# A change to a kernel

A Trainium2 kernel in raw Bass. Each change is traced through the code before it is run; then its result is given, and at the end why.

## The inputs

From the reference program:

~~~python
kernel_name = 'mk_gnn_preln_d1_gnn_r8_954763'
_drawn_inputs = setup_inputs
def setup_inputs(seed: int=0):
    np.random.seed(seed)
    _w = jnp.asarray
    def _rec_inputs():
        import jax
        import jax.numpy as jnp
        _gk = jax.random.key(seed)
        x = -0.000202 + 1 * jax.random.normal(jax.random.fold_in(_gk, 1), (12500, 128), jnp.float32)
        src = jax.random.randint(jax.random.fold_in(_gk, 2), (400000,), 0, 12500, jnp.int32)
        dst = jax.random.randint(jax.random.fold_in(_gk, 3), (400000,), 0, 12500, jnp.int32)
        _o = jnp.argsort(dst, stable=True)
        src = src[_o]
        dst = dst[_o]
        return (x, src, dst)
    x, src, dst = _rec_inputs()
    def _L0_gnn_setup():
        import jax, jax.numpy as jnp
        import numpy as np
        N_NODES = 6250
        N_EDGES = 100000
        DIM = 128
        BN_EPS = 1e-05
        key = jax.random.key(seed)
        ks = jax.random.split(key, 12)
        d = DIM
        s = 1.0 / np.sqrt(d)
        x = jax.random.normal(ks[0], (N_NODES, d), dtype=jnp.float32)
        edge_index = jax.random.randint(ks[1], (2, N_EDGES), 0, N_NODES, dtype=jnp.int64)
        W_msg = jax.random.uniform(ks[2], (d, d), jnp.float32, -s, s)
        b_msg = jax.random.uniform(ks[3], (d,), jnp.float32, -s, s)
        sa = 1.0 / np.sqrt(2 * d)
        W_att = jax.random.uniform(ks[4], (2 * d, 1), jnp.float32, -sa, sa)
        b_att = jax.random.uniform(ks[5], (1,), jnp.float32, -sa, sa)
        W_ih = jax.random.uniform(ks[6], (3 * d, d), jnp.float32, -s, s)
        b_ih = jax.random.uniform(ks[7], (3 * d,), jnp.float32, -s, s)
        W_hh = jax.random.uniform(ks[8], (3 * d, d), jnp.float32, -s, s)
        b_hh = jax.random.uniform(ks[9], (3 * d,), jnp.float32, -s, s)
        gamma = jnp.ones((d,), jnp.float32)
        beta = jnp.zeros((d,), jnp.float32)
        return {'x': x, 'edge_index': edge_index, 'W_msg': W_msg, 'b_msg': b_msg, 'W_att': W_att, 'b_att': b_att, 'W_ih': W_ih, 'b_ih': b_ih, 'W_hh': W_hh, 'b_hh': b_hh, 'gamma': gamma, 'beta': beta}
    _L0_gnn_all = _L0_gnn_setup()
    _L0_gnn_in = {k: v for k, v in _L0_gnn_all.items() if k in ('W_msg', 'b_msg', 'W_att', 'b_att', 'W_ih', 'b_ih', 'W_hh', 'b_hh', 'gamma', 'beta')}
    del _L0_gnn_all
    return {'x': x, 'src': src, 'dst': dst, 'L0_gnn_W_msg': _L0_gnn_in['W_msg'], 'L0_gnn_b_msg': _L0_gnn_in['b_msg'], 'L0_gnn_W_att': _L0_gnn_in['W_att'], 'L0_gnn_b_att': _L0_gnn_in['b_att'], 'L0_gnn_W_ih': _L0_gnn_in['W_ih'], 'L0_gnn_b_ih': _L0_gnn_in['b_ih'], 'L0_gnn_W_hh': _L0_gnn_in['W_hh'], 'L0_gnn_b_hh': _L0_gnn_in['b_hh'], 'L0_gnn_gamma': _L0_gnn_in['gamma'], 'L0_gnn_beta': _L0_gnn_in['beta']}
def setup_inputs(seed=0):
    import zlib
    import numpy as np
    out = dict(_drawn_inputs(seed))
    spreads = {'L0_gnn_gamma': (1.0, 0.2), 'L0_gnn_beta': (0.0, 0.1)}
    factors = {'L0_gnn_b_ih': 4.688, 'L0_gnn_b_hh': 4.889}
    for name, (base, spread) in spreads.items():
        noise = np.random.default_rng([zlib.crc32(name.encode()), seed]).standard_normal(out[name].shape)
        drawn = base * np.exp(spread * noise) if base else spread * noise
        out[name] = jnp.asarray(drawn.astype(out[name].dtype))
    for name, factor in factors.items():
        out[name] = (out[name] * factor).astype(out[name].dtype)
    return out
~~~

## The kernel

This version passes the check below. Parts that the changes do not touch are left out, as marked.

~~~python
from contextlib import ExitStack
import concourse.bass as bass
from concourse import mybir
F32 = mybir.dt.float32
I32 = mybir.dt.int32
U32 = mybir.dt.uint32
ALU = mybir.AluOpType
ACT = mybir.ActivationFunctionType
# ... lines 9 to 15 stand in the diff
EPS = 1e-5
BOUNDED = "node ids and counts of blocks: 0 to the number of nodes by their definition"
def up(n, m):
# ... lines 19 to 24 stand in the diff
    return (turn, b - k) if b >= k else (turn - 1, b - k + PER_TURN)
def wait_reuse(engine, semaphore, times):
    if not (isinstance(times, int) and times == 0):
        engine.wait_ge(semaphore, times)
def gnn_program(nc, x, src, dst, W_msg, b_msg, W_att, b_att, W_ih, b_ih, W_hh, b_hh, gamma, beta, out):
    NODES, D = x.shape
    EDGES = src.shape[0]
    assert D == P and EDGES % P == 0
    TILES = EDGES // P
    ROWS = next(r for r in range(P, 0, -1) if TILES % r == 0)
    COLS = TILES // ROWS
    STEPS = up(TILES, SLOTS)
    TURNS = STEPS // SLOTS
    EXTRA = up((NODES - 1) // P, SLOTS)
# ... lines 39 to 45 stand in the diff
    LAST = NODES - (CHUNKS - 1) * CHUNK
    FULL_TURNS = (CHUNKS - 1) // PER_TURN
# ... lines 48 to 53 stand in the diff
    ex_starts_dram = nc.dram_tensor("extra_starts", (EXTRA, 1), I32, kind="Internal").ap()
    def width_of(c):
        return LAST if isinstance(c, int) and c == CHUNKS - 1 else CHUNK
    with ExitStack() as ctx:
        def sb(name, shape, dt=F32):
            return ctx.enter_context(nc.sbuf_tensor(name, shape, dt))
        def sem(name):
            return ctx.enter_context(nc.semaphore(name))
        def sems(name, n):
            return [sem(f"{name}{i}") for i in range(n)]
        ident = sb("ident", [P, P])
        ones = sb("ones", [P, P])
        before = sb("before", [P, P])
        lane = sb("lane", [P, P])
        lane_p = sb("lane_p", [P, 1])
        eps = sb("eps", [P, 1])
        w_table = sb("w_table", [P, ROW])
        w_att_dst = sb("w_att_dst", [P, 1])
        w_att_dst_wide = sb("w_att_dst_wide", [P, P])
# ... lines 73 to 80 left out
        src_cols = sb("src_cols", [P, STEPS + EXTRA + SLOTS])
        dst_cols = sb("dst_cols", [P, STEPS + EXTRA])
# ... lines 83 to 85 left out
        dst_score = region[:, 0:PAD]
# ... lines 87 to 103 left out
        xbuf = sb("xbuf", [P, 4, TPC, P])
        zbuf = sb("zbuf", [P, 2, TPC, P])
        hbuf = sb("hbuf", [P, 2, CHUNK])
        rows_out = sb("rows_out", [P, 2, TPC, ROW])
        stats = sb("stats", [P, 2, TPC, 6])
        mv = sb("mv", [P, 2, TPC, 2])
        std = sb("std", [P, 2, TPC])
        rstd = sb("rstd", [P, 2, TPC])
        edge_int = sb("edge_int", [ROWS, 4, 2, P], I32)
# ... lines 113 to 120 stand in the diff
        t_blk = sb("t_blk", [P, P])
        n_blk = sb("n_blk", [P, P])
        bn_all = sb("bn_all", [P, BLOCKS, 6])
        bn_mv = sb("bn_mv", [P, 2])
        bn = sb("bn", [P, 4])
# ... lines 126 to 134 stand in the diff
        firsts_loaded = sem("firsts_loaded")
        records_loaded = sem("records_loaded")
        consts_made = sem("consts_made")
        waits_passed = sem("waits_passed")
        wide_made = sem("wide_made")
# ... lines 140 to 146 left out
        x_loaded = sems("x_loaded", 4)
        edges_loaded = sems("edges_loaded", 4)
        stats_done = sems("stats_done", 2)
# ... lines 150 to 156 stand in the diff
        score_summed = sem("score_summed")
        rows_done = sems("rows_done", 2)
        score_done = sem("score_done")
        table_stored = sems("table_stored", 2)
        h_stored = sems("h_stored", 2)
        edges_made = sems("edges_made", 2)
# ... lines 163 to 174 stand in the diff
        ex_counts_summed = sem("ex_counts_summed")
        ex_idx_made = sem("ex_idx_made")
# ... lines 177 to 182 left out
        ex_idx_first = sem("ex_idx_first")
# ... lines 184 to 190 left out
        n_done = sem("n_done")
        d_done = sem("d_done")
# ... lines 193 to 199 stand in the diff
        y_turned = sems("y_turned", 2)
        o_done = sems("o_done", 4)
        o_stored = sems("o_stored", 4)
        def record(turn, engine):
            _, values = nc.values_load_multi_w_load_instructions(
                records[0:1, bass.ds(turn, 1), 0:SLOTS + 1].rearrange("o t r -> o (t r)"), engines=[engine],
                min_val=0, max_val=NODES, skip_runtime_bounds_check_because=BOUNDED)
            return values
# ... lines 208 to 214 left out
        block = ctx.enter_context(nc.Block())
        @block.sync
# ... lines 217 to 223 stand in the diff
                else:
                    for j, n in tiles_of(LAST):
                        sp.dma_start(xbuf[0:n, b, j, :], x[c * CHUNK + j * P:c * CHUNK + j * P + n, :]
                                     ).then_inc(x_loaded[b], 16)
            def load_edges(turn, b):
                c = PER_TURN * turn + b
                done = uses(turn, b, 2) - 1
                wait_reuse(sp, edges_made[b % 2], max(done, 0) if isinstance(turn, int) else done)
# ... lines 232 to 234 left out
            def store_h(turn, b):
                c = PER_TURN * turn + b
                sp.wait_ge(h_done[b % 2], uses(turn, b, 2) + 1)
                sp.dma_start(hT_dram[:, bass.ds(c * CHUNK, width_of(c))], hbuf[:, b % 2, 0:width_of(c)]
                             ).then_inc(h_stored[b % 2], 16)
            def store_rows(turn, b):
                c = PER_TURN * turn + b
                sp.wait_ge(rows_done[b % 2], uses(turn, b, 2) + 1)
                if width_of(c) == CHUNK:
                    sp.dma_start(table[bass.ds(c * CHUNK, CHUNK), :].rearrange("(t p) d -> p t d", p=P),
                                 rows_out[:, b % 2, :, :]).then_inc(table_stored[b % 2], 16)
                else:
                    for j, n in tiles_of(LAST):
                        sp.dma_start(table[c * CHUNK + j * P:c * CHUNK + j * P + n, :],
                                     rows_out[0:n, b % 2, j, :]).then_inc(table_stored[b % 2], 16)
# ... lines 250 to 264 stand in the diff
                    load_edges(0, b)
            sp.dma_start(w_table[:, 0:D], W_msg).then_inc(table_consts, 16)
            sp.dma_start(w_table[:, D:ROW], W_att[0:D, :]).then_inc(table_consts, 16)
            sp.dma_start(w_att_dst[:, :], W_att[D:2 * D, :]).then_inc(table_consts, 16)
# ... lines 269 to 275 left out
            whole = TILES // SLOTS
# ... lines 277 to 290 left out
            for g in range(3):
                sp.dma_start(b_gates[:, g:g + 1], b_ih[g * P:(g + 1) * P].rearrange("(d o) -> d o", o=1)
                             ).then_inc(gru_consts, 16)
                sp.dma_start(b_gates[:, 3 + g:4 + g], b_hh[g * P:(g + 1) * P].rearrange("(d o) -> d o", o=1)
# ... lines 295 to 301 stand in the diff
                sp.wait_ge(ex_made, 1)
# ... lines 303 to 306 left out
            sp.wait_ge(h_stored[0], 16 * (CHUNKS // 2 + 1))
            sp.wait_ge(h_stored[1], 16 * (CHUNKS // 2))
# ... lines 309 to 331 left out
        def _(pool):
# ... lines 333 to 335 left out
            nc.gpsimd.iota(lane[:, :], [[1, P]], base=0, channel_multiplier=0,
                           allow_small_or_imprecise_dtypes=True).then_inc(consts_made, 1)
            nc.gpsimd.iota(lane_p[:, :], [[0, 1]], base=0, channel_multiplier=1,
                           allow_small_or_imprecise_dtypes=True).then_inc(consts_made, 1)
            pool.wait_ge(consts_made, 5)
            nc.gpsimd.affine_select(out=ident[:, :], in_=ones[:, :], compare_op=ALU.is_equal, fill=0.0, base=0,
                                    pattern=[[1, P]], channel_multiplier=-1).then_inc(consts_made, 1)
            nc.gpsimd.affine_select(out=before[:, :], in_=ones[:, :], compare_op=ALU.is_gt, fill=0.0, base=0,
                                    pattern=[[1, P]], channel_multiplier=-1).then_inc(consts_made, 1)
# ... lines 345 to 365 stand in the diff
                    row_ring[:, j, :], None, table,
                    bass.IndirectOffsetOnAxis(ap=idx_ring[:, j:j + 1], axis=0)).then_inc(gathered[j], 16)
# ... lines 368 to 380 stand in the diff
            pool.wait_ge(more_totalled, 2)
            with any_extra(pool, ENGINE.Pool):
                pool.wait_ge(ex_idx_made, 1)
                for i, edges in enumerate((src, dst)):
# ... lines 385 to 391 stand in the diff
        def _(act):
            def iteration(turn, b):
# ... lines 394 to 423 stand in the diff
                        for a in range(c * CHUNK, PAD, P):
                            last = nc.scalar.mul(agg[:, a:min(a + P, PAD)], ones[:, 0:min(P, PAD - a)], 0.0)
                        last.then_inc(agg_zeroed, 1)
            act.wait_ge(consts_made, 10)
            act.wait_ge(table_consts, 16 * 5)
            for b in range(PER_TURN):
                iteration(0, b)
# ... lines 431 to 451 stand in the diff
                                     ).then_inc(r_done, 1)
                nc.scalar.activation(z_blk[:, 0:w], ps[:, 7, Z_SUM][:, 0:w], ACT.Sigmoid, bias=b_rz[:, 1:2]
                                     ).then_inc(z_gate_done, 1)
            def gru_n(c, w):
                act.wait_ge(u_done, c + 1)
                nc.scalar.activation(n_blk[:, 0:w], t_blk[:, 0:w], ACT.Tanh, bias=b_gates[:, 2:3]).then_inc(n_done, 1)
# ... lines 458 to 498 stand in the diff
            gru_rz(BLOCKS - 1, LAST_BLOCK)
            gru_n(BLOCKS - 1, LAST_BLOCK)
            act.wait_ge(bn_line, 1)
            nc.scalar.activation(bn[:, 0:1], bn_mv[:, 1:2], ACT.Sqrt, bias=eps[:, 0:1]).then_inc(bn_std, 1)
            act.wait_ge(bn_line, 5)
            def scale_step(turn, b):
# ... lines 505 to 507 left out
                nc.scalar.activation(hbuf[:, r, 0:w], agg[:, bass.ds(c * CHUNK, w)], ACT.Identity,
                                     bias=bn[:, 3:4], scale=bn[:, 2:3]).then_inc(y_done[r], 1)
# ... lines 510 to 516 left out
        def _(dve):
# ... lines 518 to 521 left out
                dve.wait_ge(dve_line, line[0])
# ... lines 523 to 538 stand in the diff
                        last = nc.vector.bn_aggr(mv[0:n, r, j, :], stats[0:n, r, j, :])
# ... lines 540 to 556 stand in the diff
                                rows_out[:, r, 2 * half:2 * half + 2, :],
                                ps[:, 2 + 2 * r + half, :].rearrange("p (t d) -> p t d", t=2)[:, :, 0:ROW],
                                b_table[:, :].unsqueeze(1).broadcast_to((P, 2, ROW)), ALU.add)
                    else:
                        for j, n in tiles_of(LAST):
# ... lines 562 to 571 stand in the diff
                                    ).then_inc(wide_made, 1)
            for b in range(1, PER_TURN):
                iteration(0, b)
# ... lines 575 to 581 stand in the diff
            link(nc.vector.tensor_scalar(more_i[:, :], more_i[:, :], P.bit_length() - 1, None, ALU.arith_shift_right))
            link(nc.vector.tensor_copy(more_f[:, :], more_i[:, :]))
            nc.vector.tensor_reduce(more_row[:, :], more_f[:, :], AX_X, ALU.add).then_inc(more_counted, 1)
# ... lines 585 to 595 left out
            nc.vector.tensor_tensor(b_rz[:, :], b_gates[:, 0:2], b_gates[:, 3:5], ALU.add).then_inc(gates_kept, 1)
            for g in range(2):
                dve.wait_ge(gates_turned, g + 1)
                nc.vector.tensor_copy(gates[:, 3 * g:3 * g + 3, :],
# ... lines 600 to 618 stand in the diff
                nc.vector.scalar_tensor_tensor(out=t_blk[:, 0:w], in0=ps[:, 7, H_N][:, 0:w], scalar=b_gates[:, 5:6],
                                               in1=r_blk[:, 0:w], op0=ALU.add, op1=ALU.mult).then_inc(t_done, 1)
# ... lines 621 to 623 left out
            def gru_new(c, w):
                dve.wait_ge(n_done, c + 1)
                dve.wait_ge(h_loaded, 16 * (c + 1))
                new = agg[:, bass.ds(c * P, w)]
                nc.vector.tensor_tensor(t_blk[:, 0:w], h_blk[:, 0:w], n_blk[:, 0:w], ALU.subtract).then_inc(d_done, 1)
                dve.wait_ge(d_done, c + 1)
                nc.vector.tensor_tensor(t_blk[:, 0:w], z_blk[:, 0:w], t_blk[:, 0:w], ALU.mult).then_inc(e_done, 1)
                dve.wait_ge(e_done, c + 1)
                nc.vector.tensor_tensor(new, n_blk[:, 0:w], t_blk[:, 0:w], ALU.add).then_inc(new_done, 1)
                dve.wait_ge(new_done, c + 1)
                nc.vector.bn_stats(bn_all[:, bass.ds(c, 1), :].rearrange("p o s -> p (o s)"), new
                                   ).then_inc(block_free, 1)
            blocks_through = dve.alloc_register("dve_blocks_through")
            dve.reg_mov(blocks_through, 0)
# ... lines 638 to 662 stand in the diff
                dve.wait_ge(prefix_summed, 1)
                link(nc.vector.tensor_copy(row_before[:, :], ps[0:ROWS, 7, 0:1]))
                link(nc.vector.tensor_scalar(more_sum[:, :], more_sum[:, :], row_before[:, 0:1], None, ALU.add))
# ... lines 666 to 717 left out
            def out_step(turn, b):
                c, r = PER_TURN * turn + b, b % 2
                dve.wait_ge(y_turned[r], uses(turn, b, 2) + 1)
                wait_reuse(dve, o_stored[b], 16 * turn)
                if width_of(c) == CHUNK:
                    last = nc.vector.tensor_tensor(xbuf[:, b, :, :], ps[:, r, :].rearrange("p (t d) -> p t d", d=D),
                                                   x_again[:, bass.ds(c * TPC, TPC), :], ALU.add)
                else:
                    for j, n in tiles_of(LAST):
# ... lines 727 to 734 stand in the diff
                for b in range(PER_TURN):
# ... lines 736 to 738 left out
        def _(pe):
# ... lines 740 to 770 stand in the diff
            for b in range(1, PER_TURN):
                iteration(0, b)
# ... lines 773 to 779 stand in the diff
            pe.wait_ge(rows_done[0], CHUNKS // 2 + 1)
            pe.wait_ge(rows_done[1], CHUNKS // 2)
# ... lines 782 to 785 left out
            for g in range(2):
                for i in range(3):
                    last = nc.tensor.transpose(ps[:, 5 + g, i * P:(i + 1) * P], gates_nat[:, 3 * g + i, :], ident[:, :])
                last.then_inc(gates_turned, 1)
            pe.wait_ge(gates_kept, 3)
            pe.wait_ge(more_totalled, 2)
# ... lines 792 to 802 stand in the diff
                pe.wait_ge(block_free, c + 1)
                a, h = agg[:, bass.ds(c * P, w)], h_blk[:, 0:w]
# ... lines 805 to 810 left out
            blocks_through = pe.alloc_register("pe_blocks_through")
# ... lines 812 to 814 left out
            with pe.Fori(1, TURNS) as turn:
                _, (complete,) = nc.values_load_multi_w_load_instructions(
                    records[0:1, bass.ds(turn, 1), READY:READY + 1].rearrange("o t r -> o (t r)"),
                    engines=[ENGINE.PE], min_val=0, max_val=NODES, skip_runtime_bounds_check_because=BOUNDED)
                for j in range(SLOTS):
# ... lines 820 to 826 stand in the diff
                pe.wait_ge(prefix_made, 1)
                nc.tensor.matmul(ps[0:ROWS, 7, 0:1], before[0:ROWS, 0:ROWS], more_sum[:, COLS - 1:COLS],
# ... lines 829 to 834 left out
                for i in range(2):
                    last = nc.tensor.transpose(ps[:, 6, i * P:i * P + EXTRA], ex_f[0:EXTRA, i, :],
# ... lines 837 to 845 left out
            def back_step(turn, b):
                c, r = PER_TURN * turn + b, b % 2
                pe.wait_ge(y_done[r], uses(turn, b, 2) + 1)
                if not isinstance(turn, int) or c >= 2:
                    t2, b2 = back(turn, b, 2)
# ... lines 851 to 878 left out
~~~

## The check

Each version is built for the chip and then run in the instruction-level simulator with its race detector on. The run must end, and the outputs must be finite and agree with the reference within bounds. A version can fail by a data race, a semaphore race, a deadlock, NaN or inf, wrong values, a read of memory that it has not written, or a refusal by the build. The simulator fills memory that was never written with NaN and refuses most reads of bytes that still belong to an earlier tile.

## Change 1, to the kernel above

~~~diff
--- before.py
+++ after.py
@@ -9,7 +9,9 @@
 AX_X = mybir.AxisListType.X
 ENGINE = mybir.EngineType
 P = 128
-SLOTS = 8
+SLOTS = 16
+RING = 4
+LAG = 2
 CHUNK = 512
 TPC = CHUNK // P
 PER_TURN = 4
@@ -19,6 +21,8 @@
     return -(-n // m) * m
 def tiles_of(width):
     return [(j, min(P, width - j * P)) for j in range(-(-width // P))]
+def earlier(turn, j, k):
+    return (j - k, turn + 1) if j >= k else (j - k + SLOTS, turn)
 def uses(turn, b, ring):
     return turn * (PER_TURN // ring) + b // ring
 def back(turn, b, k):
@@ -39,7 +43,7 @@
     EXTRA_TURNS = EXTRA // SLOTS
     assert EXTRA <= P and 0 < TILES % SLOTS
     ROW = D + 1
-    REC = 12
+    REC = SLOTS + 4
     READY = SLOTS
     PAD = NODES + P
     CHUNKS = -(-NODES // CHUNK)
@@ -48,6 +52,7 @@
     assert (CHUNKS - 1) % PER_TURN == 0 and FULL_TURNS > 1
     assert COLS == CHUNKS
     BLOCKS = -(-NODES // P)
+    X_PARTS = CHUNKS // 5
     LAST_BLOCK = NODES - (BLOCKS - 1) * P
     table = nc.dram_tensor("node_table", (NODES, ROW), F32, kind="Internal").ap()
     hT_dram = nc.dram_tensor("hT_spill", (P, NODES), F32, kind="Internal").ap()
@@ -113,8 +118,8 @@
         edge_f = sb("edge_f", [ROWS, 2, 2, P])
         idx_ring = sb("idx_ring", [P, SLOTS], U32)
         row_ring = sb("row_ring", [P, SLOTS, ROW])
-        gate_ring = sb("gate_ring", [P, SLOTS, P])
-        mask_ring = sb("mask_ring", [P, SLOTS, P])
+        gate_ring = sb("gate_ring", [P, RING, P])
+        mask_ring = sb("mask_ring", [P, RING, P])
         h_blk = sb("h_blk", [P, P])
         r_blk = sb("r_blk", [P, P])
         z_blk = sb("z_blk", [P, P])
@@ -126,9 +131,8 @@
         ps = ctx.enter_context(nc.psum_tensor("ps", [P, 8, 512], F32))
         def ps_rows(b, j):
             return ps[:, 2 + 2 * b + j // 2, (j % 2) * 256:(j % 2) * 256 + ROW]
-        BANKS = 4
         def ps_slot(j):
-            return ps[:, j % BANKS, 0:P]
+            return ps[:, j % RING, 0:P]
         R_SUM, Z_SUM, I_N, H_N = (slice(g * P, (g + 1) * P) for g in range(4))
         table_consts = sem("table_consts")
         gru_consts = sem("gru_consts")
@@ -150,7 +154,8 @@
         mv_done = sems("mv_done", 2)
         std_done = sems("std_done", 2)
         rstd_done = sems("rstd_done", 2)
-        z_done = sems("z_done", 4)
+        z_first_done = sems("z_first_done", 4)
+        z_rest_done = sems("z_rest_done", 4)
         z_turned = sems("z_turned", 2)
         h_done = sems("h_done", 2)
         rows_summed = sems("rows_summed", 2)
@@ -163,12 +168,12 @@
         edges_turned = sem("edges_turned")
         edges_kept = sem("edges_kept")
         idx_first = sem("idx_first")
-        idx_ready = sems("idx_ready", SLOTS)
+        idx_ready = sems("idx_ready", SLOTS // RING)
         gathered = sems("gathered", SLOTS)
-        gate_ready = sems("gate_ready", SLOTS)
         mask_ready = sems("mask_ready", SLOTS)
         summed = sems("summed", SLOTS)
-        added = sems("added", SLOTS)
+        gates_ready = sem("gates_ready")
+        steps_added = sem("steps_added")
         prefix_made = sem("prefix_made")
         prefix_summed = sem("prefix_summed")
         ex_counted = sem("ex_counted")
@@ -193,7 +198,7 @@
         e_done = sem("e_done")
         new_done = sem("new_done")
         agg_complete = sem("agg_complete")
-        x_back = sems("x_back", CHUNKS // 5)
+        x_back = sem("x_back")
         bn_line = sem("bn_line")
         bn_std = sem("bn_std")
         y_done = sems("y_done", 2)
@@ -217,7 +222,8 @@
         def _(sp):
             def load_x(turn, b):
                 c = PER_TURN * turn + b
-                wait_reuse(sp, z_done[b], turn)
+                wait_reuse(sp, z_first_done[b], turn)
+                wait_reuse(sp, z_rest_done[b], turn)
                 if width_of(c) == CHUNK:
                     sp.dma_start(xbuf[:, b, :, :], x[bass.ds(c * CHUNK, CHUNK), :].rearrange("(t p) d -> p t d", p=P)
                                  ).then_inc(x_loaded[b], 16)
@@ -250,15 +256,14 @@
             def iteration(turn, b):
                 c = PER_TURN * turn + b
                 known = isinstance(turn, int)
-                if not known or c + 3 < CHUNKS:
-                    ahead = (turn, b + 3) if b + 3 < PER_TURN else (turn + 1, b + 3 - PER_TURN)
-                    load_x(*ahead)
-                if not known or 0 <= c - 1 < CHUNKS:
-                    store_h(*back(turn, b, 1))
                 if not known or c + 2 < CHUNKS:
                     load_edges(*((turn, b + 2) if b + 2 < PER_TURN else (turn + 1, b + 2 - PER_TURN)))
+                if not known or c + 3 < CHUNKS:
+                    load_x(*((turn, b + 3) if b + 3 < PER_TURN else (turn + 1, b + 3 - PER_TURN)))
                 if not known or 0 <= c - 2 < CHUNKS:
-                    store_rows(*back(turn, b, 2))
+                    store_h(*back(turn, b, 2))
+                if not known or 0 <= c - 3 < CHUNKS:
+                    store_rows(*back(turn, b, 3))
             for b in range(3):
                 load_x(0, b)
                 if b < 2:
@@ -295,7 +300,7 @@
                              ).then_inc(gru_consts, 16)
             sp.dma_start(gamma_c[:, :], gamma.rearrange("(d o) -> d o", o=1)).then_inc(gru_consts, 16)
             sp.dma_start(beta_c[:, :], beta.rearrange("(d o) -> d o", o=1)).then_inc(gru_consts, 16)
-            for c in range(CHUNKS - 1 - PER_TURN, CHUNKS + 2):
+            for c in range(CHUNKS - 1 - PER_TURN, CHUNKS + 3):
                 iteration(c // PER_TURN, c % PER_TURN)
             sp.wait_ge(more_totalled, 2)
             with any_extra(sp, ENGINE.SP):
@@ -345,21 +350,31 @@
             nc.gpsimd.memset(src_cols[:, TILES:], 0.0).then_inc(consts_made, 1)
             nc.gpsimd.memset(dst_cols[:, TILES:], -1.0).then_inc(consts_made, 1)
             nc.gpsimd.memset(records[:, TURNS - 1:, :], NODES).then_inc(consts_made, 1)
-            def normalise(turn, b):
-                c = PER_TURN * turn + b
-                pool.wait_ge(rstd_done[b % 2], uses(turn, b, 2) + 1)
-                wait_reuse(pool, z_turned[b % 2], uses(turn, b, 2))
-                pool.sem_inc(waits_passed, 1)
-                for j, n in tiles_of(width_of(c)):
-                    last = nc.gpsimd.tensor_scalar(zbuf[0:n, b % 2, j, :], xbuf[0:n, b, j, :], mv[0:n, b % 2, j, 0:1],
-                                                   rstd[0:n, b % 2, j:j + 1], ALU.subtract, ALU.mult)
-                last.then_inc(z_done[b], 1)
+            def iteration(turn, b):
+                c = PER_TURN * turn + b
+                known = isinstance(turn, int)
+                if not known or c < CHUNKS:
+                    pool.wait_ge(edges_loaded[b], 32 * (turn + 1))
+                    wait_reuse(pool, edges_turned, max(c - 1, 0) if known else c - 1)
+                    pool.sem_inc(waits_passed, 1)
+                    nc.gpsimd.tensor_copy(edge_f[:, b % 2, 0, :], edge_int[:, b, 0, :])
+                    nc.gpsimd.tensor_scalar(edge_f[:, b % 2, 1, :], edge_int[:, b, 1, :], edge_int[:, b, 1, 0:1], None,
+                                            ALU.subtract).then_inc(edges_made[b % 2], 1)
+                if not known or 0 <= c - 1 < CHUNKS:
+                    t1, b1 = back(turn, b, 1)
+                    r1, n = b1 % 2, tiles_of(width_of(c - 1))[0][1]
+                    pool.wait_ge(rstd_done[r1], uses(t1, b1, 2) + 1)
+                    wait_reuse(pool, z_turned[r1], uses(t1, b1, 2))
+                    pool.sem_inc(waits_passed, 1)
+                    nc.gpsimd.tensor_scalar(zbuf[0:n, r1, 0, :], xbuf[0:n, b1, 0, :], mv[0:n, r1, 0, 0:1],
+                                            rstd[0:n, r1, 0:1], ALU.subtract, ALU.mult).then_inc(z_first_done[b1], 1)
             for b in range(PER_TURN):
-                normalise(0, b)
+                iteration(0, b)
             with pool.Fori(1, FULL_TURNS) as turn:
                 for b in range(PER_TURN):
-                    normalise(turn, b)
-            normalise(FULL_TURNS, 0)
+                    iteration(turn, b)
+            for b in range(2):
+                iteration(FULL_TURNS, b)
             last_stores = 16 * (CHUNKS // 2 + len(tiles_of(LAST)))
             def gather(j):
                 nc.gpsimd.indirect_dma_start(
@@ -368,13 +383,13 @@
             def steps(turn):
                 for j in range(SLOTS):
                     pool.wait_ge(table_stored[0], last_stores)
-                    pool.wait_ge(idx_ready[j], turn)
+                    pool.wait_ge(idx_ready[j // RING], turn)
                     pool.wait_ge(summed[j], turn)
                     gather(j)
             pool.wait_ge(table_stored[0], last_stores)
             pool.wait_ge(table_stored[1], 16 * (CHUNKS // 2))
             for j in range(SLOTS):
-                pool.wait_ge(idx_first, j + 1)
+                pool.wait_ge(idx_first, 1)
                 gather(j)
             with pool.Fori(1, TURNS) as turn:
                 steps(turn)
@@ -385,7 +400,7 @@
                     nc.gpsimd.indirect_dma_start(
                         ex_int[0:EXTRA, i, :], None, edges.rearrange("(t e) -> t e", e=P),
                         bass.IndirectOffsetOnAxis(ap=ex_idx[0:EXTRA, :], axis=0)).then_inc(ex_gathered, 16)
-                pool.wait_ge(ex_idx_first, SLOTS)
+                pool.wait_ge(ex_idx_first, 1)
                 with pool.Fori(TURNS, TURNS + EXTRA_TURNS) as turn:
                     steps(turn)
         @block.scalar
@@ -394,30 +409,33 @@
                 c = PER_TURN * turn + b
                 known = isinstance(turn, int)
                 r = b % 2
-                if not known or c < CHUNKS:
-                    n = len(tiles_of(width_of(c)))
-                    act.wait_ge(mv_done[r], uses(turn, b, 2) + 1)
-                    nc.scalar.activation(std[:, r, 0:n], mv[:, r, 0:n, 1], ACT.Sqrt, bias=eps[:, 0:1]
-                                         ).then_inc(std_done[r], 1)
                 if not known or 0 <= c - 2 < CHUNKS:
-                    d, w = c - 2, width_of(c - 2)
+                    w = width_of(c - 2)
+                    act.wait_ge(z_turned[r], uses(turn, b, 2))
+                    if not known or c >= 4:
+                        act.wait_ge(h_stored[r], 16 * (uses(turn, b, 2) - 1))
+                        act.wait_ge(rows_summed[r], uses(turn, b, 2) - 1)
+                    nc.scalar.activation(hbuf[:, r, 0:w], ps[:, r, 0:w], ACT.Relu).then_inc(h_done[r], 1)
+                if not known or 0 <= c - 3 < CHUNKS:
+                    d, w = c - 3, width_of(c - 3)
                     act.wait_ge(score_summed, d + 1)
                     nc.scalar.activation(dst_score[:, bass.ds(d * CHUNK, w)], ps[:, 6, 0:w], ACT.Identity,
                                          bias=b_att_all[:, 0:1]).then_inc(score_done, 1)
+                if not known or 0 <= c - 2 < CHUNKS:
+                    d = c - 2
                     act.wait_ge(edges_turned, d + 1)
                     for i, cols in enumerate((src_cols, dst_cols)):
                         last = nc.scalar.copy(cols[:, 0:TILES].rearrange("e (p c) -> e c p", c=COLS)[:, bass.ds(d, 1), :],
                                               ps[:, 7, i * P:i * P + ROWS].unsqueeze(1))
                     last.then_inc(edges_kept, 1)
                 if not known or c < CHUNKS:
-                    w = width_of(c)
-                    act.wait_ge(z_turned[r], uses(turn, b, 2) + 1)
+                    n = len(tiles_of(width_of(c)))
+                    act.wait_ge(mv_done[r], uses(turn, b, 2) + 1)
                     if not known or c >= 2:
-                        act.wait_ge(h_stored[r], 16 * uses(turn, b, 2))
-                        act.wait_ge(rows_summed[r], uses(turn, b, 2))
-                    nc.scalar.activation(hbuf[:, r, 0:w], ps[:, r, 0:w], ACT.Relu).then_inc(h_done[r], 1)
-                    piece = CHUNK if w == CHUNK else PAD - (CHUNKS - 1) * CHUNK
-                    if piece == CHUNK:
+                        act.wait_ge(rstd_done[r], uses(turn, b, 2))
+                    nc.scalar.activation(std[:, r, 0:n], mv[:, r, 0:n, 1], ACT.Sqrt, bias=eps[:, 0:1]
+                                         ).then_inc(std_done[r], 1)
+                    if width_of(c) == CHUNK:
                         nc.scalar.mul(agg[:, bass.ds(c * CHUNK, CHUNK)].rearrange("p (t d) -> p t d", d=P),
                                       ones[:, :].unsqueeze(1).broadcast_to((P, TPC, P)), 0.0).then_inc(agg_zeroed, 1)
                     else:
@@ -431,21 +449,23 @@
             with act.Fori(1, FULL_TURNS) as turn:
                 for b in range(PER_TURN):
                     iteration(turn, b)
-            for b in range(3):
+            for b in range(PER_TURN):
                 iteration(FULL_TURNS, b)
             nc.scalar.mul(dst_score[:, NODES:PAD], ones[:, 0:PAD - NODES], 0.0).then_inc(score_done, 1)
             act.wait_ge(edges_kept, COLS)
-            for j in range(SLOTS):
-                nc.scalar.copy(idx_ring[:, j:j + 1], src_cols[:, j:j + 1]).then_inc(idx_first, 1)
+            nc.scalar.copy(idx_ring[:, :], src_cols[:, 0:SLOTS]).then_inc(idx_first, 1)
             act.wait_ge(records_made, 1)
             act.wait_ge(score_done, CHUNKS + 1)
             def gate(turn, j, start):
                 act.wait_ge(gathered[j], 16 * (turn + 1))
-                nc.scalar.copy(idx_ring[:, j:j + 1], src_cols[:, bass.ds((turn + 1) * SLOTS + j, 1)]
-                               ).then_inc(idx_ready[j], 1)
-                wait_reuse(act, mask_ready[j], turn)
-                nc.scalar.activation(gate_ring[:, j, :], dst_score[:, bass.ds(start, P)], ACT.Sigmoid,
-                                     bias=row_ring[:, j, D:ROW]).then_inc(gate_ready[j], 1)
+                if j % RING == RING - 1:
+                    first = j + 1 - RING
+                    nc.scalar.copy(idx_ring[:, first:j + 1], src_cols[:, bass.ds((turn + 1) * SLOTS + first, RING)]
+                                   ).then_inc(idx_ready[j // RING], 1)
+                k, times = earlier(turn, j, RING)
+                wait_reuse(act, mask_ready[k], times)
+                nc.scalar.activation(gate_ring[:, j % RING, :], dst_score[:, bass.ds(start, P)], ACT.Sigmoid,
+                                     bias=row_ring[:, j, D:ROW]).then_inc(gates_ready, 1)
             def gru_rz(c, w):
                 act.wait_ge(gru_summed, c + 1)
                 nc.scalar.activation(r_blk[:, 0:w], ps[:, 7, R_SUM][:, 0:w], ACT.Sigmoid, bias=b_rz[:, 0:1]
@@ -458,41 +478,37 @@
             blocks_through = act.alloc_register("act_blocks_through")
             act.reg_mov(blocks_through, 0)
             act.wait_ge(gates_kept, 3)
-            starts = record(0, ENGINE.Activation)
-            for j in range(SLOTS):
-                gate(0, j, starts[j])
-            with act.Fori(1, TURNS) as turn:
+            with act.Fori(0, TURNS) as turn:
                 starts = record(turn, ENGINE.Activation)
                 for j in range(SLOTS):
                     gate(turn, j, starts[j])
-                    if j == 4:
+                    if j == SLOTS // 2 - 2:
                         with act.If_lt(blocks_through, starts[READY]):
                             gru_rz(act.snap(blocks_through, min_val=0, max_val=BLOCKS - 2), P)
-                    if j == 6:
+                    if j == SLOTS // 2 + 2:
                         with act.If_lt(blocks_through, starts[READY]):
                             gru_n(act.snap(blocks_through, min_val=0, max_val=BLOCKS - 2), P)
                             act.reg_add(blocks_through, blocks_through, 1)
             with any_extra(act, ENGINE.Activation):
                 act.wait_ge(ex_kept, 1)
-                for j in range(SLOTS):
-                    nc.scalar.copy(idx_ring[:, j:j + 1], src_cols[:, STEPS + j:STEPS + j + 1]).then_inc(ex_idx_first, 1)
+                nc.scalar.copy(idx_ring[:, :], src_cols[:, STEPS:STEPS + SLOTS]).then_inc(ex_idx_first, 1)
                 act.wait_ge(ex_records, 16)
                 with act.Fori(TURNS, TURNS + EXTRA_TURNS) as turn:
                     starts = record(turn, ENGINE.Activation)
                     for j in range(SLOTS):
                         gate(turn, j, starts[j])
             act.wait_ge(agg_complete, 1)
-            for k in range(len(x_back)):
+            for k in range(X_PARTS):
                 a = k * 5 * CHUNK
                 if a + 5 * CHUNK <= NODES:
                     act.dma_start(x_again[:, k * 5 * TPC:(k + 1) * 5 * TPC, :],
-                                  x[a:a + 5 * CHUNK, :].rearrange("(t p) d -> p t d", p=P)).then_inc(x_back[k], 32)
+                                  x[a:a + 5 * CHUNK, :].rearrange("(t p) d -> p t d", p=P)).then_inc(x_back, 16)
                 else:
                     whole = NODES // P
                     act.dma_start(x_again[:, k * 5 * TPC:whole, :],
-                                  x[a:whole * P, :].rearrange("(t p) d -> p t d", p=P)).then_inc(x_back[k], 16)
+                                  x[a:whole * P, :].rearrange("(t p) d -> p t d", p=P)).then_inc(x_back, 16)
                     act.dma_start(x_again[0:NODES - whole * P, whole, :], x[whole * P:NODES, :]
-                                  ).then_inc(x_back[k], 16)
+                                  ).then_inc(x_back, 16)
             with act.Fori(act.snap(blocks_through, min_val=0, max_val=BLOCKS - 2), BLOCKS - 1) as c:
                 gru_rz(c, P)
                 gru_n(c, P)
@@ -523,16 +539,15 @@
             def iteration(turn, b):
                 c = PER_TURN * turn + b
                 known = isinstance(turn, int)
-                r = b % 2
                 if not known or c < CHUNKS:
-                    tiles = tiles_of(width_of(c))
+                    tiles, r = tiles_of(width_of(c)), b % 2
                     dve.wait_ge(x_loaded[b], 16 * (turn + (1 if width_of(c) == CHUNK else len(tiles))))
                     for j, n in tiles:
                         last = nc.vector.bn_stats(stats[0:n, r, j, :], xbuf[0:n, b, j, :])
                     last.then_inc(stats_done[r], 1)
                     if not known or c >= 2:
                         t2, b2 = back(turn, b, 2)
-                        dve.wait_ge(z_done[b2], t2 + 1)
+                        dve.wait_ge(z_first_done[b2], t2 + 1)
                     dve.wait_ge(stats_done[r], uses(turn, b, 2) + 1)
                     dve.sem_inc(waits_passed, 1)
                     for j, n in tiles:
@@ -540,17 +555,24 @@
                     last.then_inc(mv_done[r], 1)
                 if not known or 0 <= c - 1 < CHUNKS:
                     t1, b1 = back(turn, b, 1)
-                    r1 = b1 % 2
-                    dve.wait_ge(edges_loaded[b1], 32 * (t1 + 1))
-                    wait_reuse(dve, edges_turned, max(c - 2, 0) if known else c - 2)
-                    nc.vector.tensor_copy(edge_f[:, r1, 0, :], edge_int[:, b1, 0, :])
-                    nc.vector.tensor_scalar(edge_f[:, r1, 1, :], edge_int[:, b1, 1, :], edge_int[:, b1, 1, 0:1], None,
-                                            ALU.subtract).then_inc(edges_made[r1], 1)
-                if not known or 0 <= c - 2 < CHUNKS:
-                    d = c - 2
-                    dve.wait_ge(rows_summed[r], uses(turn, b, 2))
+                    r1, tiles = b1 % 2, tiles_of(width_of(c - 1))
+                    dve.wait_ge(std_done[r1], uses(t1, b1, 2) + 1)
+                    nc.vector.reciprocal(rstd[:, r1, 0:len(tiles)], std[:, r1, 0:len(tiles)]
+                                         ).then_inc(rstd_done[r1], 1)
+                    dve.wait_ge(rstd_done[r1], uses(t1, b1, 2) + 1)
+                    wait_reuse(dve, z_turned[r1], uses(t1, b1, 2))
+                    dve.sem_inc(waits_passed, 1)
+                    for j, n in tiles[1:]:
+                        last = nc.vector.tensor_scalar(zbuf[0:n, r1, j, :], xbuf[0:n, b1, j, :],
+                                                       mv[0:n, r1, j, 0:1], rstd[0:n, r1, j:j + 1],
+                                                       ALU.subtract, ALU.mult)
+                    last.then_inc(z_rest_done[b1], 1)
+                if not known or 0 <= c - 3 < CHUNKS:
+                    t3, b3 = back(turn, b, 3)
+                    d, r = c - 3, b3 % 2
+                    dve.wait_ge(rows_summed[r], uses(t3, b3, 2) + 1)
                     if not known or d >= 2:
-                        dve.wait_ge(table_stored[r], 16 * (uses(turn, b, 2) - 1))
+                        dve.wait_ge(table_stored[r], 16 * uses(t3, b3, 2))
                     if width_of(d) == CHUNK:
                         for half in range(2):
                             last = nc.vector.tensor_tensor(
@@ -562,10 +584,6 @@
                             last = nc.vector.tensor_tensor(rows_out[0:n, r, j, :], ps_rows(r, j)[0:n, :],
                                                            b_table[0:n, :], ALU.add)
                     last.then_inc(rows_done[r], 1)
-                if not known or c < CHUNKS:
-                    n = len(tiles_of(width_of(c)))
-                    dve.wait_ge(std_done[r], uses(turn, b, 2) + 1)
-                    nc.vector.reciprocal(rstd[:, r, 0:n], std[:, r, 0:n]).then_inc(rstd_done[r], 1)
             iteration(0, 0)
             dve.wait_ge(table_consts, 16 * 5)
             nc.vector.tensor_scalar(w_att_dst_wide[:, :], ones[:, :], w_att_dst[:, 0:1], None, ALU.mult
@@ -575,7 +593,7 @@
             with dve.Fori(1, FULL_TURNS) as turn:
                 for b in range(PER_TURN):
                     iteration(turn, b)
-            for b in range(3):
+            for b in range(PER_TURN):
                 iteration(FULL_TURNS, b)
             dve.wait_ge(firsts_loaded, 32)
             link(nc.vector.tensor_tensor(more_i[:, :], last_i[:, :], first_i[:, :], ALU.subtract))
@@ -600,19 +618,17 @@
                                       ps[:, 5 + g, 0:3 * P].rearrange("p (g d) -> p g d", d=P)).then_inc(gates_kept, 1)
             nc.vector.memset(bn[:, 0:4], 0.0).then_inc(block_free, 1)
             def mask(turn, j):
-                dve.wait_ge(gate_ready[j], turn + 1)
-                wait_reuse(dve, summed[j], turn)
+                dve.wait_ge(gates_ready, turn * SLOTS + (j + 1))
+                k, times = earlier(turn, j, RING)
+                wait_reuse(dve, summed[k], times)
                 nc.vector.scalar_tensor_tensor(
-                    out=mask_ring[:, j, :], in0=lane[:, :], scalar=dst_cols[:, bass.ds(turn * SLOTS + j, 1)],
-                    in1=gate_ring[:, j, :], op0=ALU.is_equal, op1=ALU.mult).then_inc(mask_ready[j], 1)
+                    out=mask_ring[:, j % RING, :], in0=lane[:, :], scalar=dst_cols[:, bass.ds(turn * SLOTS + j, 1)],
+                    in1=gate_ring[:, j % RING, :], op0=ALU.is_equal, op1=ALU.mult).then_inc(mask_ready[j], 1)
             def add(turn, j, start):
                 dve.wait_ge(summed[j], turn + 1)
-                if j:
-                    dve.wait_ge(added[j - 1], turn + 1)
-                else:
-                    wait_reuse(dve, added[SLOTS - 1], turn)
+                dve.wait_ge(steps_added, turn * SLOTS + j)
                 window = agg[:, bass.ds(start, P)]
-                nc.vector.tensor_tensor(window, ps_slot(j), window, ALU.add).then_inc(added[j], 1)
+                nc.vector.tensor_tensor(window, ps_slot(j), window, ALU.add).then_inc(steps_added, 1)
             def gru_tu(c, w):
                 dve.wait_ge(r_done, c + 1)
                 dve.wait_ge(z_gate_done, c + 1)
@@ -638,25 +654,21 @@
             dve.wait_ge(agg_zeroed, CHUNKS)
             dve.wait_ge(edges_kept, COLS)
             dve.wait_ge(records_made, 1)
-            starts = record(0, ENGINE.DVE)
-            for j in range(SLOTS):
-                mask(0, j)
-                if j:
-                    add(0, j - 1, starts[j - 1])
-            add(0, SLOTS - 1, starts[SLOTS - 1])
-            with dve.Fori(1, TURNS) as turn:
+            with dve.Fori(0, TURNS) as turn:
                 starts = record(turn, ENGINE.DVE)
                 for j in range(SLOTS):
                     mask(turn, j)
-                    if j:
-                        add(turn, j - 1, starts[j - 1])
-                    if j == 5:
+                    if j >= LAG:
+                        add(turn, j - LAG, starts[j - LAG])
+                    if j == SLOTS // 2:
                         with dve.If_lt(blocks_through, starts[READY]):
                             gru_tu(dve.snap(blocks_through, min_val=0, max_val=BLOCKS - 2), P)
-                add(turn, SLOTS - 1, starts[SLOTS - 1])
-                with dve.If_lt(blocks_through, starts[READY]):
-                    gru_new(dve.snap(blocks_through, min_val=0, max_val=BLOCKS - 2), P)
-                    dve.reg_add(blocks_through, blocks_through, 1)
+                    if j == SLOTS // 2 + 4:
+                        with dve.If_lt(blocks_through, starts[READY]):
+                            gru_new(dve.snap(blocks_through, min_val=0, max_val=BLOCKS - 2), P)
+                            dve.reg_add(blocks_through, blocks_through, 1)
+                for j in range(SLOTS - LAG, SLOTS):
+                    add(turn, j, starts[j])
             with any_extra(dve, ENGINE.DVE):
                 nc.vector.tensor_tensor_scan(more_sum[:, :], ones[0:ROWS, 0:COLS], more_f[:, :], 0.0, ALU.mult, ALU.add
                                              ).then_inc(prefix_made, 1)
@@ -727,8 +739,7 @@
                         last = nc.vector.tensor_tensor(xbuf[0:n, b, j, :], ps[0:n, r, j * P:(j + 1) * P],
                                                        x_again[0:n, c * TPC + j, :], ALU.add)
                 last.then_inc(o_done[b], 1)
-            for k in range(len(x_back)):
-                dve.wait_ge(x_back[k], 32)
+            dve.wait_ge(x_back, 16 * (X_PARTS + 1))
             for b in range(PER_TURN):
                 out_step(0, b)
             with dve.Fori(1, FULL_TURNS) as turn:
@@ -740,31 +751,35 @@
             def iteration(turn, b):
                 c = PER_TURN * turn + b
                 known = isinstance(turn, int)
-                r = b % 2
-                if not known or c < CHUNKS:
-                    pe.wait_ge(z_done[b], turn + 1)
-                    wait_reuse(pe, h_done[r], uses(turn, b, 2))
-                    for j, n in tiles_of(width_of(c)):
-                        last = nc.tensor.transpose(ps[:, r, j * P:j * P + n], zbuf[0:n, r, j, :], ident[0:n, 0:n])
-                    last.then_inc(z_turned[r], 1)
+                t1, b1 = back(turn, b, 1)
+                t2, b2 = back(turn, b, 2)
                 if not known or 0 <= c - 1 < CHUNKS:
-                    t1, b1 = back(turn, b, 1)
-                    d, r1, w = c - 1, b1 % 2, width_of(c - 1)
+                    r1 = b1 % 2
+                    pe.wait_ge(z_first_done[b1], t1 + 1)
+                    pe.wait_ge(z_rest_done[b1], t1 + 1)
+                    wait_reuse(pe, h_done[r1], uses(t1, b1, 2))
+                    for j, n in tiles_of(width_of(c - 1)):
+                        last = nc.tensor.transpose(ps[:, r1, j * P:j * P + n], zbuf[0:n, r1, j, :], ident[0:n, 0:n])
+                    last.then_inc(z_turned[r1], 1)
+                if not known or 0 <= c - 2 < CHUNKS:
+                    r2, w = b2 % 2, width_of(c - 2)
+                    pe.wait_ge(h_done[r2], uses(t2, b2, 2) + 1)
+                    wait_reuse(pe, score_done, c - 2)
+                    nc.tensor.matmul(ps[:, 6, 0:w], w_att_dst_wide[:, :], hbuf[:, r2, 0:w],
+                                     start=True, stop=True).then_inc(score_summed, 1)
+                if not known or 0 <= c - 1 < CHUNKS:
                     pe.wait_ge(edges_made[r1], uses(t1, b1, 2) + 1)
-                    wait_reuse(pe, edges_kept, d)
+                    wait_reuse(pe, edges_kept, c - 1)
                     for i in range(2):
                         last = nc.tensor.transpose(ps[:, 7, i * P:i * P + ROWS], edge_f[:, r1, i, :],
                                                    ident[0:ROWS, 0:ROWS])
                     last.then_inc(edges_turned, 1)
-                    pe.wait_ge(h_done[r1], uses(t1, b1, 2) + 1)
-                    wait_reuse(pe, score_done, d)
-                    nc.tensor.matmul(ps[:, 6, 0:w], w_att_dst_wide[:, :], hbuf[:, r1, 0:w],
-                                     start=True, stop=True).then_inc(score_summed, 1)
-                    wait_reuse(pe, rows_done[r1], uses(t1, b1, 2))
+                if not known or 0 <= c - 2 < CHUNKS:
+                    wait_reuse(pe, rows_done[r2], uses(t2, b2, 2))
                     for j, n in tiles_of(w):
-                        last = nc.tensor.matmul(ps_rows(r1, j)[0:n, :], hbuf[:, r1, j * P:j * P + n], w_table[:, :],
+                        last = nc.tensor.matmul(ps_rows(r2, j)[0:n, :], hbuf[:, r2, j * P:j * P + n], w_table[:, :],
                                                 start=True, stop=True)
-                    last.then_inc(rows_summed[r1], 1)
+                    last.then_inc(rows_summed[r2], 1)
             pe.wait_ge(consts_made, 10)
             iteration(0, 0)
             pe.wait_ge(wide_made, 1)
@@ -773,7 +788,7 @@
             with pe.Fori(1, FULL_TURNS) as turn:
                 for b in range(PER_TURN):
                     iteration(turn, b)
-            for b in range(2):
+            for b in range(3):
                 iteration(FULL_TURNS, b)
             pe.wait_ge(edges_kept, COLS)
             pe.wait_ge(score_done, CHUNKS)
@@ -792,11 +807,11 @@
             pe.wait_ge(records_made, 1)
             def scatter(turn, j):
                 pe.wait_ge(mask_ready[j], turn + 1)
-                if j >= BANKS:
-                    pe.wait_ge(added[j - BANKS], turn + 1)
-                else:
-                    wait_reuse(pe, added[j - BANKS + SLOTS], turn)
-                nc.tensor.matmul(ps_slot(j), row_ring[:, j, 0:D], mask_ring[:, j, :],
+                if j >= RING:
+                    pe.wait_ge(steps_added, turn * SLOTS + (j + 1 - RING))
+                elif not isinstance(turn, int):
+                    pe.wait_ge(steps_added, turn * SLOTS - (RING - 1 - j))
+                nc.tensor.matmul(ps_slot(j), row_ring[:, j, 0:D], mask_ring[:, j % RING, :],
                                  start=True, stop=True).then_inc(summed[j], 1)
             def gru(c, w):
                 pe.wait_ge(h_loaded, 16 * (c + 1))
@@ -820,7 +835,7 @@
                     scatter(turn, j)
                     if j == 1:
                         with pe.If_lt(blocks_through, complete):
-                            pe.wait_ge(added[SLOTS - 1], turn)
+                            pe.wait_ge(steps_added, turn * SLOTS)
                             gru(pe.snap(blocks_through, min_val=0, max_val=BLOCKS - 2), P)
                             pe.reg_add(blocks_through, blocks_through, 1)
             with any_extra(pe, ENGINE.PE):
~~~

### Trace

1. Hunks in order.
 - Constants: SLOTS 8→16, RING 4, LAG 2, helper `earlier`, REC 20, X_PARTS.
 - SBUF: gate_ring and mask_ring go to 4 slots; row_ring and idx_ring go to 16.
 - PSUM: `ps_slot` keeps banks 0 to 3.
 - Semaphores: z_done splits into first/rest; idx_ready is per group; gates_ready and steps_added are single counters; x_back is single.
 - SP: order and lags of stores (h lag 2, rows lag 3), tail to CHUNKS+3.
 - Pool: edge conversion plus tile 0 of the normalise.
 - ACT: Relu lag 2, score lag 3, std last, grouped idx copies, Fori from 0.
 - DVE: reciprocal moved to the next iteration, normalise of tiles 1 to 3, rows lag 3, mask/add with lag 2, moved GRU calls.
 - PE: z transposes lag 1, score and rows lag 2, scatter waits on steps_added.

2. Shapes. TILES = 3125, ROWS = 125, COLS = 25, CHUNKS = 25, STEPS = 3136, TURNS = 196, EXTRA = up(97,16) = 112, EXTRA_TURNS = 7, LAST = 212, FULL_TURNS = 6, BLOCKS = 98. `0 < TILES % SLOTS` gives 5; `EXTRA <= P` holds.

3. Space. row_ring grows by 8*129*4 = 4128 bytes per partition. gate_ring and mask_ring together shrink by 4096 bytes. The column tables grow by about 160 bytes. Growth is negligible.

4. SP loads. Does xbuf[b] get overwritten early? load_x(turn,b) waits for both `z_first_done[b]` and `z_rest_done[b]` at turn, which covers the Pool and DVE readers. load_edges for chunk 6 waits for edges_made[0] >= 2, so chunk 2 has been converted. The rule is the same for a middle chunk.

5. Tails. SP runs c = 20..27: store_h reaches chunk 24 at c = 26, store_rows at c = 27. ACT runs to 27 (score of 24), DVE to 27 (rows of 24), PE to 26, Pool to 25. All chunks are covered.

6. Cycle check at a middle c. Pool c needs edges_turned >= c-1, given by PE iteration c-1. That iteration needs z of c-2 (Pool/DVE iteration c-1), h_done of c-3 (ACT c-1) and edges_kept of c-3 (ACT c-1). ACT c-1 needs z_turned of c-3 and edges_turned of c-3, both from PE c-2. DVE c waits for table_stored of chunk c-5, issued by SP c-2. Every arrow goes back in iteration number or forward along a queue, so no cycle appears.

7. hbuf reuse at ACT c = 4: h_stored[0] >= 16 and rows_summed[0] >= 1, which is chunk 0. Correct. std reuse: rstd_done[r] >= uses, which is chunk c-2. Correct.

8. mv reuse: bn_aggr for c waits for Pool's z_first_done of c-2; ACT's read was covered by the std_done wait in DVE iteration c-1. DVE's own normalise read is earlier on its strict FIFO queue, and the stats_done wait of a later instruction on that queue follows it. rstd reuse: reciprocal for c waits for std_done of c, and ACT waited for z_turned of c-2 before it, which PE gave after z_rest_done. Ordered.

9. Waits that left with a moved block. The old DVE iteration(0,0) ended with `dve.wait_ge(std_done[r], uses(turn, b, 2) + 1)`. ACT gives std_done only after `act.wait_ge(consts_made, 10)`. That wait therefore ordered DVE behind all the constants. In the new code the reciprocal belongs to `0 <= c - 1`, so at c = 0 it is absent. Does anything between need the constants?

10. Right after iteration(0,0) stands `dve.wait_ge(table_consts, 16 * 5)` and then `nc.vector.tensor_scalar(w_att_dst_wide[:, :], ones[:, :], w_att_dst[:, 0:1], ...)`. It reads `ones`. Who writes `ones`? The affine_selects on Pool read it after `pool.wait_ge(consts_made, 5)`, of which two counts are the iotas; three come from the unprinted lines at the head of the Pool block. The total 10 = 5 + 2 selects + 3 memsets fits Pool writing it there.

11. Does another wait close it? DVE at c = 0 waits for x_loaded[0] >= 16, stats_done[0] >= 1 and table_consts >= 80. x_loaded comes from an SP DMA whose reuse wait is skipped at turn 0. table_consts comes from SP DMAs issued after the initial loads; the three printed ones have no wait on consts_made. The few unprinted lines after them must hold two more DMAs and the loop. The unprinted lines at the head of the DVE block have only room for the `link` helper, whose wait line is printed. Nothing orders Pool's write of `ones` before DVE's read. The engines are independent and synchronise only through semaphores, as the Trainium skill's architecture overview states. The memset will probably land before the DMAs in time, but there is no ordering edge.

12. Do later readers share the gap? DVE's use of `lane` comes after std_done waits from iteration(0,1), so it is ordered. PE waits for consts_made itself. Only the w_att_dst_wide instruction is exposed.

13. Edge phase. gate j waits for mask_ready of j-4: `earlier(turn, 0, 4)` = (12, turn), i.e. the previous turn's slot 12. mask waits for gates_ready = 16*turn+j+1 and summed of j-4. scatter at j = 0 in turn 1 waits for steps_added >= 13, so step 12, which used bank 0, has been added. idx group 0..3 is rewritten only after gathered[0..3] were each waited for. Closed.

14. GRU order in a turn: PE gru at j=1 after steps_added = 16*turn; ACT rz after gate 6; DVE tu after mask 8; ACT n after gate 10; DVE new after mask 12. Gate 10 needs mask 6, and mask 12 needs gate 12, which ACT reaches after gru_n, itself needing gru_tu. No cycle.

15. x_back: four full parts plus two DMAs for part 4 give 96 = 16*(5+1). The wait takes the full total, so it is sound. The record load takes 17 values instead of 9 per engine; the Trainium skill does not give a register limit.

16. Ranking. The missing order between Pool's write of `ones` and DVE's first read is present on every schedule as an absent edge, and comes in the prologue, before any later risk. The forecast is a data race reported on `ones`; the remaining doubts are the unprinted lines and the register count.

Verdict before the run: it fails with a data race (chance of passing: 13 in 100).

### Result

The version failed with a data race.

~~~text
RaceCondition: Single-core race (core 0)
READ(ones) without proper synchronization with prior op WRITE(ones) which is Pool instruction #7, but this READ is only synchronized with Pool instructions through #4.
Prior Instruction I-420 :  PL Memset out=[dt.float32@ones_set:[[128, 128], [1, 128]]] mode=Const constant=1065353216  update:S[consts_made]++1
Current Instruction I-1569 : DVE TensorScalarPtr wait:S[table_consts]>=80 out=[dt.float32@w_att_dst_wide_set:[[128, 128], [1, 128]]] in=[dt.float32@ones_set:[[128, 128], [1, 128]], dt.float32@w_att_dst_set:[[1, 128], [1, 1]]] op0=AluOpType.mult reverse0=False op1=AluOpType.bypass reverse1=False apply_transpose=False is_tensor_scalar_addr=False is_scalar_tensor_tensor=False is_tensor_tensor_scan=False negate_second_output=False  update:S[wide_made]++1
~~~

## Trying a fix

Steps 9 to 11 already found it. I-1569 is the DVE instruction that makes `w_att_dst_wide`; its wait is `table_consts` >= 80. I-420 is Pool's memset of `ones`, Pool instruction #7, while DVE is ordered only through #4. DVE needs its own wait for all 10 `consts_made` counts.

~~~diff
--- before.py
+++ after.py
@@ -586,4 +586,5 @@
                     last.then_inc(rows_done[r], 1)
             iteration(0, 0)
+            dve.wait_ge(consts_made, 10)
             dve.wait_ge(table_consts, 16 * 5)
             nc.vector.tensor_scalar(w_att_dst_wide[:, :], ones[:, :], w_att_dst[:, 0:1], None, ALU.mult
~~~

ACT and PE already wait for the same total of 10, so the count is reachable, and Pool's printed setup waits for nothing from DVE. The new edge covers `ones` and, for later DVE reads, `lane`. No deadlock should follow. The build already accepted the larger records. What remains is a fault behind the first one, in the staggered prologue, the grouped index copies or left-out lines that depend on 16 slots. Chance of passing: 77 in 100.

The patched version passed the check.

The patched version passes, so the added wait cures the reported race and nothing behind it fails the check; it was not run on a chip. "DVE needs its own wait for all 10 `consts_made` counts" overstates the need: Pool's selects read `ones` after a wait for 5. Waiting for 10 gives up DVE's overlap with Pool's selects and three later memsets, as before the change. No other place needs mending.

## Why change 1 failed

Before change 1, the `std_done` wait at the end of DVE's `iteration(0, 0)` protected the read of `ones`, indirectly: ACT had itself waited for all the constants.

The rule is the Trainium skill's: engines run in parallel and only a semaphore orders them. A chip is exposed too. A late memset would give wrong `w_att_dst_wide` and so wrong scores. This was not run on a chip.

The trace in hindsight. The forecast was right. Steps 9 to 11 decided it. Step 10 placed the write of `ones` in unprinted Pool lines, and the message confirms a Pool memset. Step 11 rested on a guess that the unprinted DVE head has "only room for the `link` helper"; the reported race bears it out, as no sufficient wait stood there. Its "probably land before the DMAs" is not shown by any run. Step 6 has a false sentence: "Every arrow goes back in iteration number or forward along a queue". PE's iteration waits for `z_first_done`, `z_rest_done` and `h_done` that Pool, DVE and ACT give in the same iteration number. Its conclusion still holds: inside one iteration those waits run from DVE's statistics to ACT and from DVE's reciprocal to Pool, and then to PE, while what ACT, DVE and Pool need from PE comes from an earlier iteration. The patched version keeps the 17-value record load that step 15 left open, and the edge-phase waits of step 13, so the check accepts both.

To carry over. When a block with a wait is moved to a later pipeline iteration, list what that wait ordered indirectly through the other engine, and look for accesses, above all in the prologue, that relied on it and now stand before the wait's new place with no other ordering.
